# A change to a kernel

A Trainium2 kernel in raw Bass. Each change is traced through the code before it is run; then its result is given, and at the end why.

## The inputs

From the reference program:

~~~python
kernel_name = 'mk_macaron_d1_jaxref_r8_0da64a'
_drawn_inputs = setup_inputs
def setup_inputs(seed: int=0):
    np.random.seed(seed)
    _w = jnp.asarray
    def _L0_attn_setup():
        import jax, jax.numpy as jnp
        import numpy as np
        BATCH, SEQ, D_EMBED, N_HEADS, D_HEAD = (1, 256, 128, 16, 64)
        MASK_VAL = 10000000000.0
        key = jax.random.key(seed)
        ks = jax.random.split(key, 5)
        s = 1.0 / np.sqrt(D_EMBED).astype(np.float32)
        return {'x': jax.random.normal(ks[0], (BATCH, SEQ, D_EMBED), jnp.float32), 'W_Q': jax.random.normal(ks[1], (N_HEADS, D_HEAD, D_EMBED), jnp.float32) * s, 'W_K': jax.random.normal(ks[2], (N_HEADS, D_HEAD, D_EMBED), jnp.float32) * s, 'W_V': jax.random.normal(ks[3], (N_HEADS, D_HEAD, D_EMBED), jnp.float32) * s, 'W_O': jax.random.normal(ks[4], (N_HEADS, D_EMBED, D_HEAD), jnp.float32) * s}
    _L0_attn_in = _L0_attn_setup()
    def _L0_ffn_setup():
        import jax, jax.numpy as jnp
        import numpy as np
        NEG_INF = jnp.float32(-1000000000.0)
        def _router(x, Wr, br, top_k=2):
            logits = jnp.einsum('bsd,de->bse', x, Wr) + br
            _, top_idx = jax.lax.top_k(logits, top_k)
            num_experts = logits.shape[-1]
            mask = jnp.any(top_idx[..., None] == jnp.arange(num_experts), axis=-2)
            sparse_logits = jnp.where(mask, logits, NEG_INF)
            weights = jax.nn.softmax(sparse_logits, axis=-1)
            return (weights, top_idx, mask)
        key = jax.random.key(seed)
        ks = jax.random.split(key, 8)
        B, S, D, E, H = (4, 256, 128, 8, 512)
        sd = 1.0 / np.sqrt(D)
        sh = 1.0 / np.sqrt(H)
        x = jax.random.normal(ks[0], (B, S, D), dtype=jnp.float32)
        Wr = jax.random.normal(ks[1], (D, E), dtype=jnp.float32) * sd
        br = jnp.zeros((E,), dtype=jnp.float32)
        W1 = jax.random.normal(ks[2], (E, D, H), dtype=jnp.float32) * sd
        b1 = jnp.zeros((E, H), dtype=jnp.float32)
        W2 = jax.random.normal(ks[3], (E, H, D), dtype=jnp.float32) * sh
        b2 = jnp.zeros((E, D), dtype=jnp.float32)
        return {'x': x, 'Wr': Wr, 'br': br, 'W1': W1, 'b1': b1, 'W2': W2, 'b2': b2}
    _L0_ffn_in = _L0_ffn_setup()
    _d = {'L0_attn_x': _L0_attn_in['x'], 'L0_attn_W_Q': _L0_attn_in['W_Q'], 'L0_attn_W_K': _L0_attn_in['W_K'], 'L0_attn_W_V': _L0_attn_in['W_V'], 'L0_attn_W_O': _L0_attn_in['W_O'], 'L0_ffn_Wr': _L0_ffn_in['Wr'], 'L0_ffn_br': _L0_ffn_in['br'], 'L0_ffn_W1': _L0_ffn_in['W1'], 'L0_ffn_b1': _L0_ffn_in['b1'], 'L0_ffn_W2': _L0_ffn_in['W2'], 'L0_ffn_b2': _L0_ffn_in['b2']}
    _x0 = _d['L0_attn_x']
    _d['L0_attn_x'] = jax.random.normal(jax.random.fold_in(jax.random.key(seed), 1), (8, 512, 128), dtype=_x0.dtype)
    del _x0
    return _d
def setup_inputs(seed=0):
    import zlib
    import numpy as np
    out = dict(_drawn_inputs(seed))
    spreads = {'L0_ffn_br': (0.0, 0.1), 'L0_ffn_b1': (0.0, 0.1), 'L0_ffn_b2': (0.0, 0.1)}
    factors = {}
    for name, (base, spread) in spreads.items():
        noise = np.random.default_rng([zlib.crc32(name.encode()), seed]).standard_normal(out[name].shape)
        drawn = base * np.exp(spread * noise) if base else spread * noise
        out[name] = jnp.asarray(drawn.astype(out[name].dtype))
    for name, factor in factors.items():
        out[name] = (out[name] * factor).astype(out[name].dtype)
    return out
~~~

## The kernel

This version passes the check below. Parts that the changes do not touch are left out, as marked.

~~~python
import concourse.bass as bass
from concourse import mybir
from contextlib import ExitStack
def macaron_block_kernel(
    nc: bass.Bass,
    x: bass.AP,
    w_q: bass.AP,
    w_k: bass.AP,
    w_v: bass.AP,
    w_o: bass.AP,
    w_r: bass.AP,
    b_r: bass.AP,
# ... lines 13 to 17 left out
):
# ... lines 19 to 25 left out
    P = 128
    BATCH, SEQ, D = x.shape
    HEADS, DH, _ = w_q.shape
    TOKENS = BATCH * SEQ
    TILES = TOKENS // P
    QT = SEQ // P
    PAIRS = HEADS // 2
    STEPS = BATCH * PAIRS
    EXPERTS, _, HIDDEN = w_1.shape
    CHUNKS = HIDDEN // P
    TOP = 2
# ... lines 37 to 44 left out
    def full_tiles(batches):
        return -(-(TOP * batches * SEQ - EXPERTS * (TS - 1)) // TS)
    UNITS = [(0, range(0, 1)), (0, range(1, 3)), (0, range(3, 5)), (0, range(5, BATCH)), *((1, range(b, b + 1)) for b in range(BATCH))]
    U1 = 4
# ... lines 49 to 52 left out
    assert SEQ == 2 * TS and FIRST_DONE < NT
    def done_after(b):
        return max(TABLES[1][-1][0] + EXPERTS, (TOP * (b + 1) * SEQ + EXPERTS * (TS - 1)) // TS)
# ... lines 56 to 63 left out
    with ctx:
        def sb(name, shape, dt=fp32):
            return ctx.enter_context(nc.sbuf_tensor(name, shape, dt))
        def sem(name):
            return ctx.enter_context(nc.semaphore(name))
        ident = sb("ident", [P, P])
        causal = sb("causal", [P, SEQ])
# ... lines 71 to 73 left out
        wq_hi, wk_hi, wv_hi = (sb(f"w{n}_hi", [D, PAIRS * P], fp32r) for n in "qkv")
        wq_lo, wk_lo, wv_lo = (sb(f"w{n}_lo", [D, PAIRS * P], fp32r) for n in "qkv")
        wo_t = sb("wo_t", [P, PAIRS * D])
# ... lines 77 to 84 left out
        y_sb = [sb(f"y_sb{i}", [P, R, D]) for i in range(YRING)]
        class Lots:
            def __init__(self, name, columns):
                self.columns, self.used = columns, 0
                self.t = sb(name, [P, columns])
            def __call__(self, columns):
                self.used += columns
                assert self.used <= self.columns
                return self.t[:, self.used - columns:self.used]
        xs = sb("xs", [P, TILES, D])
        lot = Lots("arena", 11776)
        xr0 = lot(TILES * ROW).rearrange("p (t d) -> p t d", t=TILES)
        b2g = [[lot(R * D).rearrange("p (r d) -> p r d", r=R) for i in range(4)]]
        lot.used = 0
        b2g.append([lot(R * D).rearrange("p (r d) -> p r d", r=R) for i in range(4)])
        lot.used = 0
# ... lines 101 to 107 stand in the diff
        h_t = [lot(CHUNKS * TS).rearrange("p (k m) -> p k m", k=CHUNKS) for i in range(2)]
        free = [*range(4 * R * D, behind_h_t - 2 * CHUNKS * TS, SEQ), *range(behind_h_t, lot.columns - SEQ + 1, SEQ)]
        ye = [[lot.t[:, free[TOP * b + k]:free[TOP * b + k] + SEQ].rearrange("p (t d) -> p t d", t=QT) for k in range(TOP)]
              for b in range(BATCH)]
        lot = Lots("arena2", 4 * PAIRS * D + P)
        wk_nat, wq_nat, wv_nat = (lot(PAIRS * D).rearrange("p (j e) -> p j e", j=PAIRS) for n in range(3))
        wo_nat = lot(HEADS * DH).rearrange("p (a h) -> p a h", a=HEADS)
        b1_nat = lot(P)[0:EXPERTS * CHUNKS, :]
        lot.used = 0
        inv_bc = [lot(SEQ).rearrange("p (q t) -> p q t", t=QT) for i in range(2)]
        z_sb = lot(SEQ)
        xa = [lot(SEQ).rearrange("p (t d) -> p t d", t=QT) for i in range(2)]
        xc = [lot(SEQ).rearrange("p (t d) -> p t d", t=QT) for i in range(2)]
        xn_hi = [sb(f"xn_hi{i}", [D, SEQ], fp32r) for i in range(2)]
        xn_lo = [sb(f"xn_lo{i}", [D, SEQ], fp32r) for i in range(2)]
        q_hi, q_lo, k_hi, k_lo = ([sb(f"{n}{i}", [P, SEQ], fp32r) for i in range(2)] for n in ("q_hi", "q_lo", "k_hi", "k_lo"))
# ... lines 124 to 133 left out
        xt = [sb(f"xt{i}", [D, SEQ]) for i in range(2)]
# ... lines 135 to 195 left out
        psum = ctx.enter_context(nc.psum_tensor("psum", [P, 8, 512], fp32))
        bank = [psum[:, i, :] for i in range(8)]
# ... lines 198 to 209 left out
        xt_taken = sem("xt_taken")
        logits_ps = sem("logits_ps")
        logits_taken = sem("logits_taken")
# ... lines 213 to 216 left out
        places_taken = sem("places_taken")
# ... lines 218 to 221 left out
        there_ready = sem("there_ready")
        order_ps = sem("order_ps")
        hits_ready = sem("hits_ready")
        facts_ps = sem("facts_ps")
        tabled = sem("tabled")
# ... lines 227 to 251 left out
        xn_lo_ready = sem("xn_lo_ready")
# ... lines 253 to 255 left out
        qk_lo_ready = sem("qk_lo_ready")
        v_ps = sem("v_ps")
        v_ready = sem("v_ready")
        s_ps = sem("s_ps")
        max_ready = sem("max_ready")
        exp_done = sem("exp_done")
        inv_ready = sem("inv_ready")
        inv_stored = sem("inv_stored")
        inv_loaded = [sem(f"inv_loaded{i}") for i in range(2)]
        pt_ps = sem("pt_ps")
        pt_act = sem("pt_act")
        pt_dve = sem("pt_dve")
        z_ps = sem("z_ps")
        z_ready = sem("z_ready")
        o_ps = sem("o_ps")
        o_added = sem("o_added")
# ... lines 272 to 278 stand in the diff
                skip_runtime_bounds_check_because="the table holds rows of x_slots, and experts clamped to the last")
            return values[0]
        def expert(engine, f, n):
            return number_of(engine, e_i[f], n, EXPERTS - 1)
        def starts_table(f, n):
            return n in [n0 for n0, _, _ in TABLES[f]]
        def table_of(f, n):
            return [n0 <= n < n1 for n0, n1, _ in TABLES[f]].index(True)
        def tables(f, t):
            return f * len(TABLES[0]) + t + 1
        def stored(n):
            return 16 * (n // YRING + 1)
        def last_in_place(j, tiles):
            return [n for n in range(tiles) if n % YRING == j][-1]
        def batch_rows(rows, b):
            return rows[b * SEQ:(b + 1) * SEQ, :].rearrange("(t p) d -> p t d", p=P)
        def unit_tiles(u):
            batches = UNITS[u][1]
            return slice(batches[0] * QT, (batches[-1] + 1) * QT)
        def rows_of(u):
            f, batches = UNITS[u]
            return xr1[batches[0] % 2] if f else xr0[:, unit_tiles(u), :]
# ... lines 301 to 317 stand in the diff
            b, s = divmod(i, PAIRS)
            if s == 0 and b >= 2:
                return b - 2
            return BATCH - 2 if i == STEPS - 1 else None
        TURN_STEP, PUT_STEP, JOIN_STEP = 4, 4, 5
        KEY_STEP, ORDER_STEP, LIST_STEP = 2, 3, 5
        def prob_tile(i, h, t):
            return probs[i % 2][h][:, P_COL[t]:P_COL[t] + (t + 1) * P]
        block = ctx.enter_context(nc.Block())
        @block.sync
        def _(sp):
            def blank_rows(f, row):
                rows = x_slots[f][bass.ds(row, TS), :].rearrange("(p r) d -> p (r d)", r=R)
                return sp.dma_start(rows, blank[:, :])
            x_tiles = x_rows.rearrange("(t p) d -> p t d", p=P)
# ... lines 333 to 350 left out
            def know(f, n):
                if starts_table(f, n):
                    sp.wait_ge(tabled, tables(f, table_of(f, n)))
                known[f, n] = number_of(mybir.EngineType.SP, row_i[f], n, SPARE), expert(mybir.EngineType.SP, f, n)
            def load_tile(f, n):
# ... lines 356 to 359 left out
                if f == 0 and 0 <= n - BLANK_AT < 4:
                    if n == BLANK_AT:
                        sp.wait_ge(tabled, tables(0, 2))
                    blank_ends(0, 2 * (n - BLANK_AT), 2)
                wait(sp, w1_lo_ready, c - WRING + 1)
# ... lines 365 to 378 left out
                wait(sp, row_taken, c - XRING + 1)
# ... lines 380 to 401 left out
            for i in range(STEPS):
                spread_sums(i)
                if STEPS - 4 <= i < STEPS - 4 + XRING:
                    load_tile(1, i - (STEPS - 4))
# ... lines 406 to 419 left out
        def _(pool):
            pool.memset(blank[:, :], 0.0)
            pool.memset(ident[:, :], 0.0)
            pool.memset(causal[:, :], 0.0)
# ... lines 424 to 434 left out
            pool.affine_select(out=ident[:, :], in_=ident[:, :], compare_op=ALU.not_equal, fill=1.0, base=0,
# ... lines 436 to 456 left out
            pool.affine_select(out=causal[:, SEQ - P:SEQ], in_=causal[:, SEQ - P:SEQ], compare_op=ALU.is_ge, fill=MASKED, base=0,
# ... lines 458 to 513 left out
            for u in range(U1):
                pool.wait_ge(routed, u + 1)
                for t in range(unit_tiles(u).stop - unit_tiles(u).start):
                    for k in range(TOP):
                        number_put = TOP * (unit_tiles(u).start + t) + k
                        keep_beside(number_put)
                        wait(pool, x_lane[number_put % UNDERWAY], 16 * (number_put // UNDERWAY))
# ... lines 521 to 529 left out
            for i in range(STEPS):
                b, s = divmod(i, PAIRS)
                pool.wait_ge(s_ps, S_USES * i + 1)
                if i == 0:
                    join(1)
                if s < QT and b + 2 < BATCH:
                    if s == 0:
                        pool.wait_ge(xat_ps, b + 1)
                        wait(pool, joined, b + 1)
# ... lines 539 to 564 left out
        def _(act):
# ... lines 566 to 572 left out
            def take_rows(g, source):
                act.wait_ge(xrt_ps, g + 1)
                wait(act, logits_ps, g - 1)
                act.activation(xt[g % 2][:, :], source, ACT.Copy).then_inc(xt_taken, 1)
# ... lines 577 to 580 left out
            def take_weights(n):
# ... lines 582 to 584 left out
                act.activation(dst[:, cols], WT_BANKS[n % 3], ACT.Copy, scale=SCALE if n < 2 else 1.0).then_inc(wt_hi_ready, 1)
            def prepare_bias():
                act.wait_ge(bias_ps, 1)
                act.activation(b1_t[:, :], bank[5][:, 0:EXPERTS * CHUNKS], ACT.Copy).then_inc(bias_ready, 1)
            def take_for_attention(b, source):
                act.wait_ge(xat_ps, b + 1)
                act.activation(xn_hi[b % 2][:, :], source, ACT.Copy).then_inc(xn_hi_ready, 1)
            def high_w(f, n):
                c = f * NT + n
                act.wait_ge(w1_loaded[n % WRING], 16 * (c // WRING + 1))
                wait(act, up_ps, 2 * (c - 1))
                act.activation(w1_hi[n % 2][:, :], w1_raw[n % WRING][:, :], ACT.Copy).then_inc(w1_hi_ready, 1)
            def high_x(f, n):
                c = f * NT + n
                act.wait_ge(xgt_ps, c + 1)
                wait(act, up_ps, 2 * (c - 1))
                act.activation(xg_hi[n % 2][:, :], XT_BANK[:, 0:TS], ACT.Copy).then_inc(xg_hi_ready, 1)
            def relu(f, n):
                c = f * NT + n
                if starts_table(f, n):
                    act.wait_ge(tabled, tables(f, table_of(f, n)))
                e = expert(mybir.EngineType.Activation, f, n)
                wait(act, y_ps, c - 1)
# ... lines 608 to 614 left out
            def experts(f):
# ... lines 616 to 629 left out
                if f == 0:
                    take_for_attention(0, RING_A)
            def take_q(i):
                act.wait_ge(qk_ps, 2 * i + 1)
                wait(act, s_ps, S_USES * (i - 1))
                act.activation(q_hi[i % 2][:, :], Q_BANK, ACT.Copy).then_inc(q_hi_ready, 1)
            def take_k(i):
                act.wait_ge(qk_ps, 2 * i + 2)
                act.activation(k_hi[i % 2][:, :], K_BANK, ACT.Copy).then_inc(k_hi_ready, 1)
            def take_v(c, ring):
                act.wait_ge(v_ps, c + 1)
                wait(act, z_ps, V_PAIRS * (c // QT - 1))
                act.activation(v_sb[c // QT % 2][:, c % QT, :], ring, ACT.Copy).then_inc(v_ready, 1)
            def exps(i, use, tiles):
                act.wait_ge(max_ready, S_USES * i + use + 1)
                for t in tiles:
                    for h in range(2):
# ... lines 647 to 658 stand in the diff
                for c in range(QT - 1):
                    take_v(c, (RING_A, RING_B)[c % 2])
# ... lines 661 to 670 stand in the diff
                    exps(i, 1, [2])
                    if i == STEPS - 1:
                        act.wait_ge(s_ps, S_USES * (STEPS - 1))
                        high_w(1, 0)
                        high_x(1, 0)
                    if s == TURN_STEP and b + 1 < BATCH:
                        take_for_attention(b + 1, RING_A)
                    if s == route_step(b) and b > 0:
                        take_rows(BATCH + b - 1, RING_A)
                    if i + QT - 1 < STEPS:
# ... lines 681 to 690 stand in the diff
            def normalise_unit(u):
                act.wait_ge(norm_ready, u + 1)
                for g in UNITS[u][1]:
                    normalise(g)
            normalise_unit(0)
            for u in range(U1):
                for g in UNITS[u][1]:
                    take_rows(g, bank[6 + g % 2])
                if u == U1 - 2:
                    for n in range(3):
                        take_weights(n)
                if u + 1 < U1:
                    normalise_unit(u + 1)
                    take_gates(u)
            for n in range(3, 8):
                take_weights(n)
# ... lines 707 to 718 left out
        def _(dve):
# ... lines 720 to 728 left out
            def go_on(work, steps=1):
                for n, _ in enumerate(work):
# ... lines 731 to 738 left out
            def measure(tokens, col):
                for n in range(tokens.shape[1]):
                    ins = dve.bn_stats(bn[:, col + n, :], tokens[:, n, :])
# ... lines 742 to 784 left out
            def normalise(tokens, dst, col, ready):
                for n in range(tokens.shape[1]):
                    ins = dve.tensor_scalar(dst[:, n, 0:D], tokens[:, n, :], mean[:, col + n:col + n + 1],
                                            rstd[:, col + n:col + n + 1], ALU.subtract, ALU.mult)
# ... lines 789 to 797 left out
            def take_logits(u, source):
                w = width(u)
                dve.wait_ge(logits_ps, (UNITS[u][1][-1] + 1) + BATCH * UNITS[u][0])
                dve.tensor_tensor(logit[:, 0:w, :], source[:, 0:w * EXPERTS].rearrange("p (t e) -> p t e", e=EXPERTS),
                                  per_expert(br_bc[:, :], u), ALU.add).then_inc(logits_taken, 1)
            def choose(u):
                w = width(u)
                rows = rows_of(u)
                dve.wait_ge(logits_taken, u + 1)
# ... lines 807 to 834 left out
            def place_rows(u, source):
# ... lines 836 to 843 left out
                dve.tensor_tensor(ahead, ahead, source[:, w * EXPERTS:(w + 1) * EXPERTS], ALU.add).then_inc(places_taken, 1)
                yield
                dve.wait_ge(places_taken, u + 1)
# ... lines 847 to 857 left out
                both = [P, TOP, w, EXPERTS]
                step = mark(dve.tensor_tensor(at[:, :, 0:w, :], hot[:, :, 0:w, :],
                                              place[:, 0:w, :].rearrange("p (o t) e -> p o t e", o=1).broadcast_to(both), ALU.mult))
# ... lines 861 to 880 left out
            def seek_tiles(f, t, ahead):
# ... lines 882 to 891 left out
                if f == 0:
                    dve.scalar_tensor_tensor(out=there_bf[:, :], in0=facts[:, 2:3], scalar=1.0 if last else float(TS), in1=todo[f][:, :],
                                             op0=ALU.is_ge, op1=ALU.mult).then_inc(there_ready, 1)
                else:
# ... lines 896 to 899 left out
                    dve.tensor_scalar(key_diag[:, :], ident[:, :], key[:, 0:1], None, ALU.mult).then_inc(key_ready, 1)
# ... lines 901 to 910 left out
            def compare_tiles(t, source):
                dve.wait_ge(keys_ps, t + 1)
                dve.tensor_scalar(later_bf[:, :], source[:, 0:P], key[:, 0:1], there[:, 0:1],
                                  ALU.is_gt, ALU.mult).then_inc(there_ready, 1)
                yield
            def order_tiles(f, t, source):
                n0, n1, _ = TABLES[f][t]
                w = n1 - n0
                dve.wait_ge(order_ps, tables(f, t))
# ... lines 920 to 925 left out
                ins.then_inc(hits_ready, 1)
# ... lines 927 to 935 left out
            def write_table(f, t, source):
# ... lines 937 to 939 left out
                dve.wait_ge(facts_ps, tables(f, t))
# ... lines 941 to 953 left out
                dve.tensor_scalar(e_i[f][:, cols], e_i[f][:, cols], float(EXPERTS - 1), None, ALU.min).then_inc(tabled, 1)
# ... lines 955 to 1000 left out
            def take_row(f, n, work=()):
                c = f * NT + n
                if starts_table(f, n):
                    dve.wait_ge(tabled, tables(f, table_of(f, n)))
# ... lines 1005 to 1048 left out
            def split_for_attention(b):
                dve.wait_ge(xn_hi_ready, b + 1)
                dve.tensor_tensor(xn_lo[b % 2][:, :], RING_A, xn_hi[b % 2][:, :].bitcast(fp32),
                                  ALU.subtract).then_inc(xn_lo_ready, 1)
            def experts(f):
# ... lines 1054 to 1060 left out
                for n in range(f, NT):
# ... lines 1062 to 1110 left out
                    if n + 1 < NT:
# ... lines 1112 to 1114 left out
                        if f == 0 and n == 0:
                            work = place_rows(U1 - 1, bank[4])
# ... lines 1117 to 1130 left out
                        low_w(f, n + 2)
                    go_on(among)
                take_y(f, NT - 2)
                finish(work)
                if f == 0:
                    split_for_attention(0)
                take_y(f, NT - 1)
            def split_q(i):
                dve.wait_ge(q_hi_ready, i + 1)
                dve.tensor_tensor(q_lo[i % 2][:, :], Q_BANK, q_hi[i % 2][:, :].bitcast(fp32), ALU.subtract).then_inc(qk_lo_ready, 1)
            def split_k(i):
                dve.wait_ge(k_hi_ready, i + 1)
                dve.tensor_tensor(k_lo[i % 2][:, :], K_BANK, k_hi[i % 2][:, :].bitcast(fp32), ALU.subtract).then_inc(qk_lo_ready, 1)
            def maxima(i, use, tiles):
                dve.wait_ge(s_ps, S_USES * i + use + 1)
                wait(dve, exp_done, S_USES * (i - 1))
# ... lines 1147 to 1153 stand in the diff
            def invert(i):
# ... lines 1155 to 1164 stand in the diff
                wait(dve, o_ps, i)
                dve.tensor_tensor(z_sb.rearrange("p (t q) -> p t q", t=QT), RING_C.rearrange("p (t q) -> p t q", t=QT),
                                  inv_bc[i % 2].rearrange("p q t -> p t q"), ALU.mult).then_inc(z_ready, 1)
            def batch_of(b):
                return xs[:, b * QT:(b + 1) * QT, :]
            def add_out(b):
                dve.wait_ge(o_ps, PAIRS * (b + 1))
                dve.tensor_tensor(batch_of(b), O_BANK.rearrange("p (t d) -> p t d", t=QT), batch_of(b), ALU.add).then_inc(o_added, 1)
                dve.wait_ge(o_added, b + 1)
            def second_rows(b, col):
                if b >= 2:
                    dve.wait_ge(x_put[b - 2], SCATTERED)
                yield from normalise(batch_of(b), xr1[b % 2], col, xr_ready)
            def combine(b):
                for k in range(TOP):
                    dve.wait_ge(ye_loaded[b], 16 * TOP)
# ... lines 1181 to 1203 left out
            def first_norm():
                dve.wait_ge(ya_loaded[0], SCATTERED)
                link(dve.tensor_tensor(batch_of(0), batch_of(0), xa[0], ALU.add))
                yield
                dve.tensor_tensor(batch_of(0), batch_of(0), xc[0], ALU.add).then_inc(joined, 1)
                dve.wait_ge(joined, 1)
                yield
                yield from measure(batch_of(0), 0)
                yield from moments(slice(0, QT))
                yield from normalise(batch_of(0), xa[0], 0, xa_ready)
            def attention():
                split_q(0)
                split_k(0)
                work = iter(())
                for i in range(STEPS):
                    b, s = divmod(i, PAIRS)
# ... lines 1220 to 1229 stand in the diff
                        else:
                            work = next_measures(0)
                        if b == BATCH - 1:
                            work = chain_of(work, seek_tiles(1, 0, next_row[1]))
                        work = chain_of(work, norms(b))
                    go_on(work, 4)
                    if i + 1 < STEPS:
# ... lines 1237 to 1243 stand in the diff
                        work = next_measures(b)
                        if b >= 2:
                            work = chain_of(place_rows(U1 + b - 2, RING_A), work)
                    if b > 0 and s == route_step(b) + 1:
                        finish(work)
                        take_logits(U1 + b - 1, RING_A)
                        work = choose(U1 + b - 1)
                    if b == BATCH - 1 and s == KEY_STEP:
                        finish(compare_tiles(0, RING_A))
                    if b == BATCH - 1 and s == ORDER_STEP:
                        finish(order_tiles(1, 0, RING_A))
                    if b == BATCH - 1 and s == LIST_STEP:
                        finish(write_table(1, 0, RING_A[:, P:]))
                    if i == STEPS - 1:
                        low_w(1, 0)
                        low_x(1, 0)
                        work = place_rows(U1 + BATCH - 2, RING_A)
                    go_on(work, 5)
                    if i > 0:
                        divide_by_sums(i - 1)
                    if s == route_step(b) + 2:
                        finish(work)
# ... lines 1266 to 1273 stand in the diff
                divide_by_sums(STEPS - 1)
                finish(compare_tiles(1, AUX))
                take_row(1, 1)
                low_w(1, 2)
                add_out(BATCH - 1)
            def unit_moments(u):
                cols = unit_tiles(u)
                yield from moments(cols)
                dve.scalar_tensor_tensor(out=shift[:, cols], in0=mean[:, cols], scalar=-1.0, in1=rstd[:, cols],
                                         op0=ALU.mult, op1=ALU.mult).then_inc(norm_ready, 1)
                yield
            def unit_measures(u):
                dve.wait_ge(x_loaded[u], 16)
                yield from measure(xs[:, unit_tiles(u), :], unit_tiles(u).start)
            def name_tiles():
                dve.tensor_scalar(its_expert[:, 0:1], number[:, :], EXPERTS - 1, None, ALU.bitwise_and)
# ... lines 1290 to 1303 left out
            for u in range(U1):
                take_logits(u, bank[5])
# ... lines 1306 to 1308 left out
                if u + 1 < U1:
                    finish(place_rows(u, bank[4]))
                if u + 2 < U1:
                    finish(unit_moments(u + 2))
                if u == 1:
# ... lines 1314 to 1316 left out
                    finish(order_tiles(0, 0, bank[3]))
                    finish(write_table(0, 0, bank[3]))
# ... lines 1319 to 1331 left out
        def _(pe):
            def transpose_rows(g, rows, dst):
                pe.wait_ge(xr_ready, g + 1)
                for t in range(QT):
                    ins = pe.transpose(dst[:, t * P:(t + 1) * P], rows[:, t, 0:D], ident[:, :])
                ins.then_inc(xrt_ps, 1)
            def logits(g, dst, col):
                pe.wait_ge(xt_taken, g + 1)
                for t in range(QT):
                    to = col + t * EXPERTS
# ... lines 1342 to 1358 left out
            def order_tiles(f, t, dst):
                pe.wait_ge(there_ready, tables(f, t))
                ahead, of = (later_bf[:, :], ones_bf[:, 0:1]) if f else (before_bf[:, :], there_bf[:, :])
                pe.matmul(dst[:, 0:1], ahead, of, start=True, stop=True).then_inc(order_ps, 1)
            def list_tiles(f, t, dst):
                pe.wait_ge(hits_ready, tables(f, t))
                pe.matmul(dst[:, 8:8 + 3 * NT], ones[:, :], hits[:, :, :].rearrange("p i n -> p (i n)"), start=True, stop=True).then_inc(facts_ps, 1)
            def prepare_bias():
                rows = EXPERTS * CHUNKS
                pe.transpose(bank[5][:, 0:rows], b1_nat, ident[0:rows, 0:rows]).then_inc(bias_ps, 1)
            def prepare_weights(n):
                pe.wait_ge(w_loaded, 64)
                wait(pe, wt_hi_ready, n - 2)
                wait(pe, wt_lo_ready, min(n - 2, 6))
                for a in range(4):
                    j = 4 * (n % 2) + a
                    rows = (wq_nat, wk_nat, wv_nat)[n // 2][:, j, :] if n < 6 else wo_nat[:, 2 * j:2 * j + 2, :].rearrange("e a h -> e (a h)")
                    ins = pe.transpose(WT_BANKS[n % 3][:, a * P:(a + 1) * P], rows, ident[:, :])
# ... lines 1377 to 1381 left out
            def transpose_x(f, n):
                c = f * NT + n
                pe.wait_ge(xg_loaded[n % XRING], 16 * (c // XRING + 1))
                wait(pe, xg_lo_ready, c)
                for r in range(R):
                    ins = pe.transpose(XT_BANK[:, r * P:(r + 1) * P], xg[n % XRING][:, r * ROW:r * ROW + D], ident[:, :])
                ins.then_inc(xgt_ps, 1)
            def up(f, n):
# ... lines 1390 to 1392 left out
                wait(pe, h_ready, 2 * (c - 1))
# ... lines 1394 to 1399 left out
            def down(f, n):
# ... lines 1401 to 1403 left out
                wait(pe, y_ready, c - 1)
# ... lines 1405 to 1411 left out
            def know(f, n):
                if starts_table(f, n):
                    pe.wait_ge(tabled, tables(f, table_of(f, n)))
                known[f, n] = expert(mybir.EngineType.PE, f, n)
            def turn_for_attention(b):
                pe.wait_ge(xa_ready, b + 1)
                for t in range(QT):
                    ins = pe.transpose(RING_A[:, t * P:(t + 1) * P], xa[b % 2][:, t, :], ident[:, :])
                ins.then_inc(xat_ps, 1)
            def experts(f):
# ... lines 1422 to 1424 left out
                for n in range(f, NT):
# ... lines 1426 to 1428 left out
                    if f == 0 and n == 1:
                        pe.wait_ge(places_taken, U1)
                    up(f, n)
                    if f == 1 and n == 1:
                        project_out(STEPS - 1)
# ... lines 1434 to 1441 left out
                    if f == 0 and n == 3:
                        pe.wait_ge(tabled, tables(0, 1))
                    if f == 0 and n in (1, 3):
                        order_tiles(0, 1 + n // 2, AUX)
                    if f == 0 and n in (2, 4):
                        list_tiles(0, n // 2, AUX)
                    if f == 1 and n == 1:
                        order_tiles(1, 1, AUX[:, P:])
                    if f == 1 and n == 2:
                        list_tiles(1, 1, AUX[:, 2 * P:])
                    if f == 1 and n == 4:
                        pe.wait_ge(tabled, tables(1, 1))
# ... lines 1454 to 1456 left out
                    if f == 1 and n == 8:
                        pe.wait_ge(logits_taken, U1 + 8)
# ... lines 1459 to 1463 left out
                    if f == 1 and n == 13:
                        list_tiles(1, 2, AUX[:, 2 * P:])
# ... lines 1466 to 1468 left out
            def project_qk(i):
                b = i // PAIRS
                pair = pair_cols(i)
                if i % PAIRS == 0:
                    pe.wait_ge(xn_lo_ready, b + 1)
                split_matmul(Q_BANK, wq_hi[:, pair], wq_lo[:, pair], xn_hi[b % 2][:, :], xn_lo[b % 2][:, :]).then_inc(qk_ps, 1)
                split_matmul(K_BANK, wk_hi[:, pair], wk_lo[:, pair], xn_hi[b % 2][:, :], xn_lo[b % 2][:, :]).then_inc(qk_ps, 1)
            def project_v(c, ring):
                first = c // V_PAIRS * V_PAIRS
                b = first // PAIRS
                if c % PAIRS == 0:
                    pe.wait_ge(xn_lo_ready, b + 1)
                rows = slice(c % QT * P, (c % QT + 1) * P)
                cols = slice(pair_cols(first).start, pair_cols(first).start + V_PAIRS * P)
                split_matmul(ring, xn_hi[b % 2][:, rows], xn_lo[b % 2][:, rows], wv_hi[:, cols], wv_lo[:, cols]).then_inc(v_ps, 1)
            def scores(i, t):
                tile = slice(t * P, (t + 1) * P)
                for n, (k, q) in enumerate(((k_lo, q_hi), (k_hi, q_lo), (k_hi, q_hi))):
# ... lines 1487 to 1510 stand in the diff
                pe.wait_ge(pt_dve, PT_DVE * (i + 1))
                for k in range(QT):
                    for h in range(2):
# ... lines 1514 to 1520 stand in the diff
                wait(pe, o_added, i // PAIRS)
                for t in range(QT):
                    ins = pe.matmul(O_BANK[:, t * D:(t + 1) * D], z_sb[:, t * P:(t + 1) * P], wo_t[:, pair_cols(i)],
# ... lines 1524 to 1545 stand in the diff
                        pe.wait_ge(v_ready, c - 1)
# ... lines 1547 to 1566 stand in the diff
                    else:
# ... lines 1568 to 1579 stand in the diff
                        transpose_rows(BATCH + b - 1, rows_of(U1 + b - 1), RING_A)
                    if b > 0 and s == route_step(b) + 1:
                        logits(BATCH + b - 1, RING_A, 0)
                    if counted(i) is not None:
                        count(U1 + counted(i), RING_A)
                    if b == BATCH - 1 and s == KEY_STEP:
                        spread_keys(0, RING_A)
                    if b == BATCH - 1 and s == ORDER_STEP:
# ... lines 1588 to 1608 stand in the diff
            pe.wait_ge(const_ready, 2)
            pe.wait_ge(router_w_loaded, 48)
            for u in range(U1):
                batches = UNITS[u][1]
                for n, g in enumerate(batches):
                    wait(pe, xt_taken, g - 1)
                    transpose_rows(g, xr0[:, g * QT:(g + 1) * QT, :], bank[6 + g % 2])
                    if n == 0 and u > 0:
                        pe.wait_ge(logits_taken, u)
                    if n == (1 if u == U1 - 1 else 0) and u > 0:
                        wait(pe, places_taken, u - 1)
                        count(u - 1, bank[4])
                    if n > 0:
                        logits(g - 1, bank[5], (n - 1) * QT * EXPERTS)
                logits(batches[-1], bank[5], (len(batches) - 1) * QT * EXPERTS)
                if u == 2:
                    for n in range(3):
                        prepare_weights(n)
                    order_tiles(0, 0, bank[3])
                    list_tiles(0, 0, bank[3])
            for n in range(3, 8):
                prepare_weights(n)
            pe.wait_ge(logits_taken, U1)
            prepare_bias()
            pe.wait_ge(places_taken, U1 - 1)
            count(U1 - 1, bank[4])
# ... lines 1635 to 1644 left out
def kernel(**inputs):
# ... lines 1646 to 1655 left out
    for i, (shape, dtype) in enumerate(_OUTS):
# ... lines 1657 to 1661 left out
~~~

## The check

Each version is built for the chip and then run in the instruction-level simulator with its race detector on. The run must end, and the outputs must be finite and agree with the reference within bounds. A version can fail by a data race, a semaphore race, a deadlock, NaN or inf, wrong values, a read of memory that it has not written, or a refusal by the build. The simulator fills memory that was never written with NaN and refuses most reads of bytes that still belong to an earlier tile.

## Change 1, to the kernel above

~~~diff
--- before.py
+++ after.py
@@ -101,7 +101,7 @@
         P_COL = [0, P, 3 * P, 6 * P]
         PT_COL = [0, 4 * P, 7 * P, 9 * P]
         probs = [[lot(10 * P) for h in range(2)] for i in range(2)]
-        probs_t = [lot(10 * P) for h in range(2)]
+        probs_t = lot(20 * P)
         v_sb = [lot(QT * 4 * P).rearrange("p (k m) -> p k m", k=QT) for i in range(2)]
         lot.used -= 2 * QT * 4 * P
         behind_h_t = lot.used + 2 * CHUNKS * TS
@@ -272,7 +272,7 @@
         def wait(engine, semaphore, value):
             if value > 0:
                 engine.wait_ge(semaphore, value)
-        S_USES, PT_USES, PT_ACT, PT_DVE, V_PAIRS = 3, 6, 4, 2, 4
+        S_USES, PT_USES, PT_ACT, PT_DVE, V_PAIRS = 3, 5, 3, 2, 4
         def number_of(engine, table, n, most_it_can_be):
             _, values = nc.values_load_multi_w_load_instructions(
                 table[0:1, n:n + 1], engines=[engine], min_val=0, max_val=most_it_can_be,
@@ -301,17 +301,23 @@
         SCATTERED = 16 * TOP * QT
         def pair_cols(i):
             return slice(i % PAIRS * P, (i % PAIRS + 1) * P)
-        LONG, SHORT = psum[:, 0:2, :], psum[:, 2:4, :]
+        LONG, SHORT, SIDES = bank[0:2], bank[2:4], bank[4:8:2]
         RING_A, RING_B, RING_C, O_BANK = bank[4:8]
         Q_BANK, K_BANK = bank[2:4]
         XT_BANK, AUX = bank[2], bank[3]
         WT_BANKS = [bank[0], bank[1], bank[2]]
         H_BANKS = [(bank[0], bank[1]), (bank[4], bank[5])]
         Y_BANKS = [bank[6], bank[7]]
-        def score_tile(t):
-            both = (LONG, LONG, SHORT, LONG)[t]
-            col = P if t == 1 else 0
-            return both[:, :, col:col + (t + 1) * P]
+        def score_tile(t, h):
+            both = (SIDES, SIDES, SHORT, LONG)[t]
+            col = 2 * P if t == 0 else 0
+            return both[h][:, col:col + (t + 1) * P]
+        def turned_bank(i, g):
+            if i == STEPS - 1:
+                return (RING_B, RING_A, RING_C, RING_B, RING_A)[g]
+            return (RING_B, LONG[0], LONG[1], RING_B, LONG[0])[g]
+        def four_turned(g):
+            return probs_t[:, g * 4 * P:(g + 1) * 4 * P]
         def route_step(b):
             return 5 if b + 1 < BATCH else 4
         def counted(i):
@@ -647,12 +653,11 @@
                         ins = act.activation(prob_tile(i, h, t), prob_tile(i, h, t), ACT.Exp, scale=-1.0,
                                              bias=neg_max[i % 2][:, h, t:t + 1], accum_out=row_sum[i % 2][:, h, t:t + 1])
                 ins.then_inc(exp_done, 1)
-            def transposed(i, h):
-                act.wait_ge(pt_ps, PT_USES * i + 3 * h + 1)
+            def transposed(i):
                 wait(act, z_ps, i)
-                act.activation(probs_t[h][:, 0:4 * P], RING_A, ACT.Copy).then_inc(pt_act, 1)
-                act.wait_ge(pt_ps, PT_USES * i + 3 * h + 3)
-                act.activation(probs_t[h][:, 8 * P:10 * P], RING_C[:, 0:2 * P], ACT.Copy).then_inc(pt_act, 1)
+                for g in (0, 2, 3):
+                    act.wait_ge(pt_ps, PT_USES * i + g + 1)
+                    act.activation(four_turned(g), turned_bank(i, g), ACT.Copy).then_inc(pt_act, 1)
             def attention():
                 take_q(0)
                 take_k(0)
@@ -661,10 +666,8 @@
                 for i in range(STEPS):
                     b, s = divmod(i, PAIRS)
                     if i > 0:
-                        transposed(i - 1, 0)
+                        transposed(i - 1)
                     exps(i, 0, [3])
-                    if i > 0:
-                        transposed(i - 1, 1)
                     if i + 1 < STEPS:
                         take_q(i + 1)
                         take_k(i + 1)
@@ -681,10 +684,9 @@
                         take_v(i + QT - 1, RING_B)
                     if counted(i) is not None:
                         take_gates(U1 + counted(i))
-                    exps(i, 2, [0, 1])
+                    exps(i, 2, [1, 0])
                 relu(1, 0)
-                transposed(STEPS - 1, 0)
-                transposed(STEPS - 1, 1)
+                transposed(STEPS - 1)
                 high_w(1, 1)
                 high_x(1, 1)
                 high_w(1, 2)
@@ -1147,7 +1149,7 @@
                 wait(dve, pt_ps, PT_USES * (i - 1))
                 for t in tiles:
                     for h in range(2):
-                        ins = dve.tensor_tensor_reduce(out=prob_tile(i, h, t), in0=score_tile(t)[:, h, :], in1=causal[:, SEQ - (t + 1) * P:SEQ],
+                        ins = dve.tensor_tensor_reduce(out=prob_tile(i, h, t), in0=score_tile(t, h), in1=causal[:, SEQ - (t + 1) * P:SEQ],
                                                        scale=-1.0, scalar=-2.0 * MASKED, op0=ALU.add, op1=ALU.min,
                                                        accum_out=neg_max[i % 2][:, h, t:t + 1])
                 ins.then_inc(max_ready, 1)
@@ -1155,10 +1157,10 @@
                 dve.wait_ge(exp_done, S_USES * (i + 1))
                 wait(dve, inv_stored, 16 * (i - 1))
                 dve.reciprocal(inv_sum[i % 2][:, :, :], row_sum[i % 2][:, :, :]).then_inc(inv_ready, 1)
-            def transposed(i, h):
-                dve.wait_ge(pt_ps, PT_USES * i + 3 * h + 2)
+            def transposed(i, g):
+                dve.wait_ge(pt_ps, PT_USES * i + g + 1)
                 wait(dve, z_ps, i)
-                dve.tensor_copy(probs_t[h][:, 4 * P:8 * P], RING_B).then_inc(pt_dve, 1)
+                dve.tensor_copy(four_turned(g), turned_bank(i, g)).then_inc(pt_dve, 1)
             def divide_by_sums(i):
                 dve.wait_ge(z_ps, i + 1)
                 dve.wait_ge(inv_loaded[i % 2], 32 * (i // 2 + 1))
@@ -1220,10 +1222,12 @@
                     maxima(i, 0, [3])
                     if i > 0:
                         invert(i - 1)
-                        transposed(i - 1, 0)
                     maxima(i, 1, [2])
                     if i > 0:
                         transposed(i - 1, 1)
+                    maxima(i, 2, [1, 0])
+                    if i > 0:
+                        transposed(i - 1, 4)
                     if s == 1:
                         if b > 0:
                             add_out(b - 1)
@@ -1237,7 +1241,6 @@
                         split_q(i + 1)
                         split_k(i + 1)
                     go_on(work, 2)
-                    maxima(i, 2, [0, 1])
                     if s == TURN_STEP and b + 1 < BATCH:
                         split_for_attention(b + 1)
                     if s == 0 and b > 0:
@@ -1266,8 +1269,8 @@
                 invert(STEPS - 1)
                 finish(work)
                 finish(seek_tiles(1, 1, next_row[1]))
-                transposed(STEPS - 1, 0)
                 transposed(STEPS - 1, 1)
+                transposed(STEPS - 1, 4)
                 take_row(1, 0)
                 low_w(1, 1)
                 low_x(1, 1)
@@ -1487,24 +1490,41 @@
                     k, q = k[i % 2], q[i % 2]
                     for h in range(2):
                         m = slice(h * DH, (h + 1) * DH)
-                        ins = pe.matmul(score_tile(t)[:, h, :], k[m, tile], q[m, 0:(t + 1) * P], start=(n == 0), stop=(n == 2))
+                        ins = pe.matmul(score_tile(t, h), k[m, tile], q[m, 0:(t + 1) * P], start=(n == 0), stop=(n == 2))
                 return ins
-            def transposes(i, h):
-                src = probs[i % 2][h]
-                def square(k, t):
-                    return src[:, P_COL[t] + k * P:P_COL[t] + (k + 1) * P]
-                wait(pe, pt_act, PT_ACT * i + 1 if h else 0)
-                for t in range(QT):
-                    ins = pe.transpose(RING_A[:, t * P:(t + 1) * P], square(0, t), ident[:, :])
-                ins.then_inc(pt_ps, 1)
-                wait(pe, pt_dve, PT_DVE * i + 1 if h else 0)
-                for n, (k, t) in enumerate(((1, 1), (1, 2), (1, 3), (2, 2))):
-                    ins = pe.transpose(RING_B[:, n * P:(n + 1) * P], square(k, t), ident[:, :])
-                ins.then_inc(pt_ps, 1)
-                wait(pe, pt_act, PT_ACT * i + 2 if h else 0)
-                for n, (k, t) in enumerate(((2, 3), (3, 3))):
-                    ins = pe.transpose(RING_C[:, n * P:(n + 1) * P], square(k, t), ident[:, :])
-                ins.then_inc(pt_ps, 1)
+            def ring_a_taken(i):
+                b, s = divmod(i, PAIRS)
+                if s == TURN_STEP and b + 1 < BATCH:
+                    pe.wait_ge(xn_lo_ready, b + 2)
+                if b > 0 and s == route_step(b):
+                    pe.wait_ge(xt_taken, BATCH + b)
+                if b > 0 and s == route_step(b) + 1:
+                    pe.wait_ge(logits_taken, U1 + b)
+                if counted(i) is not None:
+                    pe.wait_ge(places_taken, U1 + counted(i) + 1)
+                if b == BATCH - 1 and s == KEY_STEP:
+                    pe.wait_ge(there_ready, tables(1, 0))
+                if b == BATCH - 1 and s == ORDER_STEP:
+                    pe.wait_ge(hits_ready, tables(1, 0))
+                if b == BATCH - 1 and s == LIST_STEP:
+                    pe.wait_ge(tabled, tables(1, 0))
+            def transposes(i):
+                squares = [(h, k, t) for h in range(2) for k in range(QT) for t in range(k, QT)]
+                for g in range(5):
+                    if i < STEPS - 1 and g == 1:
+                        pe.wait_ge(max_ready, S_USES * (i + 1) + 1)
+                    if i == STEPS - 1 and g == 1:
+                        ring_a_taken(i)
+                    if i == STEPS - 1 and g == 2:
+                        pe.wait_ge(z_ready, i)
+                    if g == 3:
+                        pe.wait_ge(pt_act, PT_ACT * i + 1)
+                    if g == 4:
+                        pe.wait_ge(pt_dve, PT_DVE * i + 1)
+                    for n, (h, k, t) in enumerate(squares[4 * g:4 * g + 4]):
+                        col = P_COL[t] + k * P
+                        ins = pe.transpose(turned_bank(i, g)[:, n * P:(n + 1) * P], probs[i % 2][h][:, col:col + P], ident[:, :])
+                    ins.then_inc(pt_ps, 1)
             def attend(i):
                 pe.wait_ge(v_ready, QT * (i // V_PAIRS + 1))
                 pe.wait_ge(pt_act, PT_ACT * (i + 1))
@@ -1514,7 +1534,7 @@
                         m = slice(h * DH, (h + 1) * DH)
                         col = i % V_PAIRS * P + h * DH
                         ins = pe.matmul(RING_C[m, k * P:SEQ], v_sb[i // V_PAIRS % 2][:, k, col:col + DH],
-                                        probs_t[h][:, PT_COL[k]:PT_COL[k] + SEQ - k * P], start=(k == 0), stop=(k == QT - 1))
+                                        probs_t[:, h * 10 * P + PT_COL[k]:h * 10 * P + PT_COL[k] + SEQ - k * P], start=(k == 0), stop=(k == QT - 1))
                 ins.then_inc(z_ps, 1)
             def project_out(i):
                 pe.wait_ge(z_ready, i + 1)
@@ -1524,22 +1544,6 @@
                                     start=(i % PAIRS == 0 and t == 0), stop=(i % PAIRS == PAIRS - 1), skip_group_check=True)
                 ins.then_inc(o_ps, 1)
             def attention():
-                def ring_a_taken(i):
-                    b, s = divmod(i, PAIRS)
-                    if s == TURN_STEP and b + 1 < BATCH:
-                        pe.wait_ge(xn_lo_ready, b + 2)
-                    if b > 0 and s == route_step(b):
-                        pe.wait_ge(xt_taken, BATCH + b)
-                    if b > 0 and s == route_step(b) + 1:
-                        pe.wait_ge(logits_taken, U1 + b)
-                    if counted(i) is not None:
-                        pe.wait_ge(places_taken, U1 + counted(i) + 1)
-                    if b == BATCH - 1 and s == KEY_STEP:
-                        pe.wait_ge(there_ready, tables(1, 0))
-                    if b == BATCH - 1 and s == ORDER_STEP:
-                        pe.wait_ge(hits_ready, tables(1, 0))
-                    if b == BATCH - 1 and s == LIST_STEP:
-                        pe.wait_ge(tabled, tables(1, 0))
                 project_qk(0)
                 for c in range(QT - 1):
                     if c > 1:
@@ -1547,20 +1551,22 @@
                     project_v(c, (RING_A, RING_B)[c % 2])
                 for i in range(STEPS):
                     b, s = divmod(i, PAIRS)
-                    wait(pe, max_ready, S_USES * i)
                     pe.wait_ge(qk_lo_ready, 2 * (i + 1))
                     scores(i, 3).then_inc(s_ps, 1)
                     scores(i, 2).then_inc(s_ps, 1)
-                    if i > 0:
-                        pe.wait_ge(v_ready, min(i + QT - 1, STEPS))
+                    if i == 0:
+                        pe.wait_ge(v_ready, QT - 1)
+                    else:
                         ring_a_taken(i - 1)
-                        pe.wait_ge(exp_done, S_USES * i)
                         wait(pe, z_ready, i - 1)
-                        transposes(i - 1, 0)
+                    scores(i, 1)
+                    scores(i, 0).then_inc(s_ps, 1)
                     if i > 1:
                         project_out(i - 2)
                     if i > 0:
-                        transposes(i - 1, 1)
+                        pe.wait_ge(v_ready, min(i + QT - 1, STEPS))
+                        pe.wait_ge(exp_done, S_USES * i)
+                        transposes(i - 1)
                     if i + 1 < STEPS:
                         pe.wait_ge(max_ready, S_USES * i + 2)
                         project_qk(i + 1)
@@ -1568,12 +1574,13 @@
                         pe.wait_ge(max_ready, S_USES * i + 2)
                         transpose_x(1, 0)
                     if i + QT - 1 < STEPS:
-                        wait(pe, pt_dve, PT_DVE * i)
+                        wait(pe, pt_act, PT_ACT * i)
                         if i == 0:
                             pe.wait_ge(v_ready, QT - 2)
                         project_v(i + QT - 1, RING_B)
                     if i > 0:
                         pe.wait_ge(pt_act, PT_ACT * i)
+                    pe.wait_ge(max_ready, S_USES * (i + 1))
                     if s == TURN_STEP and b + 1 < BATCH:
                         turn_for_attention(b + 1)
                     if b > 0 and s == route_step(b):
@@ -1588,21 +1595,15 @@
                         order_tiles(1, 0, RING_A)
                     if b == BATCH - 1 and s == LIST_STEP:
                         list_tiles(1, 0, RING_A[:, P:])
-                    pe.wait_ge(max_ready, S_USES * i + 1)
-                    scores(i, 0)
-                    scores(i, 1).then_inc(s_ps, 1)
                     if i > 0:
                         attend(i - 1)
                 pe.wait_ge(max_ready, S_USES * STEPS)
                 up(1, 0)
                 know(1, 0)
                 pe.wait_ge(exp_done, S_USES * STEPS)
-                ring_a_taken(STEPS - 1)
-                pe.wait_ge(z_ready, STEPS - 1)
-                transposes(STEPS - 1, 0)
+                transposes(STEPS - 1)
                 project_out(STEPS - 2)
                 spread_keys(1, AUX)
-                transposes(STEPS - 1, 1)
                 know(1, 1)
                 transpose_x(1, 1)
                 attend(STEPS - 1)
~~~

### Trace

1. Hunks in order.
- `probs_t` becomes one lot of 20·P instead of two of 10·P.
- `PT_USES, PT_ACT` go from 6, 4 to 5, 3; `PT_DVE` stays 2.
- `LONG`, `SHORT` and `SIDES` become lists of banks: (0,1), (2,3), (4,6). `score_tile(t, h)`, `turned_bank` and `four_turned` appear.
- ACT copies groups 0, 2, 3 in one call before `exps(i, 0, [3])`. DVE copies groups 1 and 4.
- `maxima(i, 2, [1, 0])` moves ahead of the DVE's pending work.
- `transposes(i)` runs five groups of four squares. `ring_a_taken` moves outwards.
- `attend` indexes the flat `probs_t`. PE computes scores 1 and 0 early in the step, and the tail is reordered.

2. Layout. `squares` per head is k=0: t=0..3, k=1: t=1..3, k=2: t=2,3, k=3: t=3, which is 10 squares, 20 for both heads, five groups of four. Starts of k are at squares 0, 4, 7, 9, and `PT_COL` is 0, 4P, 7P, 9P. Head 1 starts at 10P, as `h * 10 * P` reads. Group 2 holds squares 8..11 and straddles the heads, which the flat buffer permits. All 20P columns are written before `attend`. The arena total is unchanged.

3. Score shapes. t=3 takes 512 columns of banks 0/1; t=2 takes 384 of banks 2/3; t=1 takes columns 0:256 of banks 4/6; t=0 takes 256:384 of the same. Does t=0's `start` spoil t=1? In the Trainium skill's PSUM page, `first_mm` clears bits over the bank but no data. `scores(i, 1)` finishes its three matmuls per bank before `scores(i, 0)` starts, so nothing accumulates on cleared bits. The two heads' row tiles write different banks, so that page's row-tile collision does not arise.

4. Banks 4 and 6 at i=0. `pe.wait_ge(v_ready, QT - 1)` is 3: chunks 0 and 2 of RING_A and chunk 1 of RING_B have been read. Bank 6 was last a `Y_BANKS` bank, read by `take_y(f, NT - 1)` or `NT - 2`. PE has `qk_lo_ready` 2, posted by DVE's `split_k(0)`, behind both `take_y` calls on the DVE's FIFO queue. That closes the earlier first write.

5. RING_A at i>0, before `scores(i, 1)`. The old code also held `exp_done` S_USES·i there; the new one holds only `ring_a_taken(i - 1)` and `z_ready`. Which ACT reads of RING_A did `exp_done` cover? `take_for_attention` is covered by `xn_lo_ready` b+2, since `split_for_attention` follows `xn_hi_ready`. `take_rows(BATCH+b-1)` raises `xt_taken` to BATCH+b, the value waited for. The DVE readers are covered by `logits_taken`, `places_taken`, `there_ready`, `hits_ready` and `tabled`. `take_gates` has a left-out body; at startup PE overwrites bank 4 with the next `count` behind `places_taken`, which gives no sign that it reads the counts. The previous scores in bank 4 were read by `maxima(i-1, 2)`, covered by the end-of-step `max_ready` S_USES·i.

6. RING_C. At i=10, `attend(8)` wrote it at step 9 and `divide_by_sums(8)` read it; `wait(pe, z_ready, 9)` stands before `scores(10, 1)`. `attend(9)` writes it again at the end of step 10 behind `max_ready` 33, which is `maxima(10, 2)`. At i=1 there is no z yet and the scores of step 0 were released by `max_ready` 3. Ordered both ways.

7. LONG as transpose destination, i=10 with `transposes(9)`. Group 1 waits `max_ready` 3·10+1=31: `maxima(10, 0)` has read both LONG banks. Group 2 writes bank 1 under the same wait. Group 4 reuses bank 0 after `pt_dve` 19, the copy of group 1. `scores(11, 3)` overwrites banks 0/1; PE already has `pt_act` 30 and, through `attend(9)`, `pt_dve` 20. Removing `wait(pe, max_ready, S_USES * i)` at the step's head is covered by the end-of-step wait for the same value.

8. RING_B. Group 0 follows `v_ready` min(i+3, 64); chunk i+2 was projected in step i-1, so its copy is done. Group 3 waits `pt_act` 3(i-1)+1, group 0's copy. `project_v(i+3)` waits `pt_act` 3i, so group 3 has been read. At i=0 `v_ready` 2 covers chunk 1.

9. SBUF reuse. Both copiers wait `z_ps` i, so `attend(i-1)` has finished with the single `probs_t`. `maxima(i)` waits `pt_ps` 5(i-1), all of `transposes(i-2)`, before rewriting `probs[i % 2]`. `attend` waits `pt_act` 3(i+1) and `pt_dve` 2(i+1): three and two copies per step, matching.

10. Does `s_ps` rising earlier release a write too soon? `take_q(i+1)` needs only scores(i-1) done, `s_ps` 3i. For `high_w(1, 0)`, `s_ps` 189 still means scores(62); `project_qk(63)` is known done to ACT from `take_k(63)`, and the last `take_v` from step 60. Aliases in left-out lines cannot be checked further.

11. Cycle check in a middle step. PE issues scores 3, 2, 1, 0 needing only step i-1 work. DVE: `maxima(i,0)`, `invert(i-1)`, `maxima(i,1)`, copy 1, `maxima(i,2)`, copy 4. ACT: copies 0, 2, 3, then `exps(i,0)`. Group 1 needs `maxima(i,0)`; group 3 needs ACT's copy 0; group 4 needs DVE's copy 1; `maxima(i,2)` needs scores issued before the transposes. No arrow turns back. `project_out(8b)` needs `o_added` b, from `add_out(b-1)` one step earlier, whose `o_ps` 8b comes from `project_out(8b-1)`, now ahead of the transposes in step 8b+1.

12. Last step. `up(1, 0)` takes banks 0/1, so `turned_bank(63, g)` is RING_B, RING_A, RING_C, RING_B, RING_A. Group 1 waits `ring_a_taken(63)`: counted is 6, `places_taken` 11, and DVE runs `finish(work)` before its copy. Group 2 waits `z_ready` 63, `divide_by_sums(62)`, in DVE's step 63. Groups 3 and 4 wait copies 0 and 1, on the right banks. ACT runs `relu(1, 0)` first, which needs `up(1, 0)`, already issued. `spread_keys(1, AUX)` now follows the transposes; DVE finishes `seek_tiles` before its copies and needs AUX only after `divide_by_sums(63)`. `up(1, 1)` on banks 4/5 follows `attend(63)`'s waits.

13. Legality: PSUM-to-SBUF copies of 512 fp32 on ACT and DVE, and one-bank transposes, are allowed. Other uses of `LONG`, or of `pt_ps` counts, in left-out lines cannot be excluded.

14. Weighing: no fault found. The riskiest new access is `scores(i, 1)` into RING_A and RING_C early in the step, closed by `ring_a_taken(i - 1)` with `wait(pe, z_ready, i - 1)`. The forecast is a pass; the residue is an unseen alias guard or reader, which would show as a race.

Verdict before the run: it passes the check (chance of passing: 88 in 100).

### Result

The version failed with a data race.

~~~text
PsumBankConflict: PSUM bank conflict (core 0): DVE READ(psum) and the earlier PE WRITE(psum) both use PSUM bank 4, partitions 0-31, and nothing orders them: the earlier instruction is PE instruction #5162 and engine DVE is only synchronized with PE instructions through #5161.
Prior Instruction I-21679 :  PE Matmult wait:S[hits_ready]>=4 out=[dt.float32@psum_set+2184:[[4096, 128], [1, 117]]] in=[dt.float32@hits_set:[[117, 128], [1, 117]], dt.float32@ones_set:[[128, 128], [1, 128]]] start_tensor_calc=True stop_tensor_calc=True tile_size=(128, 128) tile_position=(0, 0)  update:S[facts_ps]++1
Current Instruction I-12649 : DVE TensorTensor wait:S[logits_ps]>=15 out=[dt.float32@logit_set:[[96, 128], [1, 32]]] in=[dt.float32@psum_set+2048:[[4096, 128], [1, 32]], dt.float32@br_bc_set:[[8, 128], [0, 4], [1, 8]]] op=AluOpType.add  update:S[logits_taken]++1
~~~

## Trying a fix

The PE matmul waits `hits_ready` >= 4 and raises `facts_ps`. Its output at 2184 is 2048 + P + 8, so it is `list_tiles(1, 0, RING_A[:, P:])` in bank 4. The DVE read waits `logits_ps` >= 15, which is `take_logits(U1 + b - 1, RING_A)` with b = 7. `route_step(7) + 1` and `LIST_STEP` are both 5, so PE issues `logits` and then the list matmul in one step, and the read waits only for the former. Before the change, `maxima(i, 2, [0, 1])` stood before `take_logits`, and its `s_ps` came from scores issued after `list_tiles`. Moving those scores and maxima ahead removed that order. A repair that leaves both in bank 4 must order the read and the matmul. A PE wait for `logits_taken` 11 does so without restoring the late scores. No other printed attention step puts two results for different readers in RING_A after its scores.

~~~diff
--- before.py
+++ after.py
@@ -1595,4 +1595,5 @@
                         order_tiles(1, 0, RING_A)
                     if b == BATCH - 1 and s == LIST_STEP:
+                        pe.wait_ge(logits_taken, U1 + b)
                         list_tiles(1, 0, RING_A[:, P:])
                     if i > 0:
~~~

`take_logits` posts `logits_taken` 11 after its read of bank 4, so the list matmul now follows it. `logits` is issued before the wait, and DVE calls `write_table`, which needs `facts_ps`, only after `take_logits`, so no printed cycle appears. No count or space changes. The risk is pending DVE work in left-out bodies that needs `attend`, or a later fault in steps 62, 63 or the expert tail, which the first failure may have hidden. Chance of passing: 82 in 100.

The patched version passed the check.

The run confirms that the wait orders the pair and that no second fault shows in the check; the patched version was not run on a chip. This is a cure: the facts matmul now follows the read, and the early scores stay. PE now holds `list_tiles` and the `attend(60)` behind it until `take_logits` has read. A DVE wait for `facts_ps` 4 before `take_logits` is another place, not run.

## Why change 1 failed

The deciding rule is in the Trainium skill's PSUM page: two engines on one bank and quadrant collide even at disjoint columns. Until the change, the late increment of `s_ps` and the DVE's wait for it fenced the facts from the logits read. On a chip the harm comes when the two accesses overlap (not run): `PSUM_COLLISION`, status 1004 and wrong data read.

The trace in hindsight. Step 5 was true as far as it went, but too narrow. It tested whether PE's next-step write of RING_A waits for this step's readers, and closed the DVE readers with "covered by `logits_taken`, `places_taken`, `there_ready`, `hits_ready` and `tabled`". It never asked whether a DVE read could meet a PE write issued later in the same step.

Step 11 treated the early `maxima(i, 2)` only as a question of cycles. Step 10 asked what an earlier `s_ps` releases, but looked only at writers on ACT, not at reads that had leaned on the late increment. Step 14 then wrongly found no fault: it named the early `scores(i, 1)` as the riskiest new access and passed over the order that `list_tiles` and `take_logits` had lost. The patched version leaves those early scores as they are and passes.

Step 5 also closed `take_gates` on a startup `count` that "gives no sign" of a read, which is an inference from missing evidence. The message does not bear on it.

To carry over. When a change moves a matmul's semaphore increment and its wait earlier in a step, list every PE write that the old increment followed, and check that each access by another engine to the same PSUM bank and quadrant, at any column, which the old wait ordered with that write, is still ordered with it, before or after, directly or through other waits. Evaluate the step conditions for the last batch, where several can coincide.
